# A change to a kernel

A Trainium2 kernel in Tile. Each change is traced through the code before it is run; then its result is given, and at the end why.

## The inputs

From the reference program:

~~~python
kernel_name = 'mk_prb_d1_jaxref_r4_e43d69'
_drawn_inputs = setup_inputs
def setup_inputs(seed: int=0):
    np.random.seed(seed)
    _w = jnp.asarray
    def _L0_attn_setup():
        import jax, jax.numpy as jnp
        import numpy as np
        import math
        D_MODEL = 256
        NUM_HEADS = 16
        D_HEAD = D_MODEL // NUM_HEADS
        N_FREQ = D_HEAD // 2 + 1
        COMPRESSION_RATIO = 0.5
        def _spectral_filter(t, mask):
            tf = jnp.fft.rfft(t, axis=-1)
            tf = tf * mask
            return jnp.fft.irfft(tf, n=t.shape[-1], axis=-1).astype(t.dtype)
        key = jax.random.key(seed)
        k_x, k_qkv, k_out, k_b, k_m = jax.random.split(key, 5)
        B, S = (2, 512)
        x = jax.random.normal(k_x, (B, S, D_MODEL), dtype=jnp.float32)
        w_qkv = jax.random.normal(k_qkv, (D_MODEL, 3 * D_MODEL), dtype=jnp.float32) / math.sqrt(D_MODEL)
        w_out = jax.random.normal(k_out, (D_MODEL, D_MODEL), dtype=jnp.float32) / math.sqrt(D_MODEL)
        b_out = jax.random.normal(k_b, (D_MODEL,), dtype=jnp.float32) * 0.01
        init_logit = math.log(COMPRESSION_RATIO / (1.0 - COMPRESSION_RATIO))
        mask_logits = init_logit + 0.1 * jax.random.normal(k_m, (N_FREQ,), dtype=jnp.float32)
        return {'x': x, 'w_qkv': w_qkv, 'w_out': w_out, 'b_out': b_out, 'mask_logits': mask_logits}
    _L0_attn_in = _L0_attn_setup()
    def _L0_ffn_setup():
        import jax, jax.numpy as jnp
        import numpy as np
        import math
        BETA = 0.9
        THRESHOLD = 1.0
        NUM_STEPS = 5
        ALPHA = 2.0
        @jax.custom_vjp
        def spike_fn(u):
            return (u > 0).astype(u.dtype)
        def _spike_fwd(u):
            return (spike_fn(u), u)
        def _spike_bwd(u, g):
            s = jnp.pi / 2.0 * ALPHA * u
            return (g * (ALPHA / 2.0) / (1.0 + s * s),)
        spike_fn.defvjp(_spike_fwd, _spike_bwd)
        key = jax.random.key(seed)
        k1, k2, k3 = jax.random.split(key, 3)
        n_embd = 256
        x = jax.random.normal(k1, (4, 512, n_embd), dtype=jnp.float32)
        W_fc = jax.random.normal(k2, (4 * n_embd, n_embd), dtype=jnp.float32) / math.sqrt(n_embd)
        W_proj = jax.random.normal(k3, (n_embd, 4 * n_embd), dtype=jnp.float32) / math.sqrt(4 * n_embd)
        return {'x': x, 'W_fc': W_fc, 'W_proj': W_proj}
    _L0_ffn_in = _L0_ffn_setup()
    _d = {'L0_attn_x': _L0_attn_in['x'], 'L0_attn_w_qkv': _L0_attn_in['w_qkv'], 'L0_attn_w_out': _L0_attn_in['w_out'], 'L0_attn_b_out': _L0_attn_in['b_out'], 'L0_attn_mask_logits': _L0_attn_in['mask_logits'], 'L0_ffn_W_fc': _L0_ffn_in['W_fc'], 'L0_ffn_W_proj': _L0_ffn_in['W_proj']}
    _x0 = _d['L0_attn_x']
    _d['L0_attn_x'] = jax.random.normal(jax.random.fold_in(jax.random.key(seed), 1), (2, 2048, 256), dtype=_x0.dtype)
    del _x0
    return _d
def setup_inputs(seed=0):
    import zlib
    import numpy as np
    out = dict(_drawn_inputs(seed))
    spreads = {}
    factors = {'L0_attn_b_out': 7.009, 'L0_attn_mask_logits': 35.705}
    for name, (base, spread) in spreads.items():
        noise = np.random.default_rng([zlib.crc32(name.encode()), seed]).standard_normal(out[name].shape)
        drawn = base * np.exp(spread * noise) if base else spread * noise
        out[name] = jnp.asarray(drawn.astype(out[name].dtype))
    for name, factor in factors.items():
        out[name] = (out[name] * factor).astype(out[name].dtype)
    return out
~~~

## The kernel

This version passes the check below.

~~~python
from contextlib import ExitStack
import concourse.bass as bass
import concourse.tile as tile
from concourse import mybir
from concourse.bass import ds
from concourse.masks import make_identity
from concourse._compat import with_exitstack
F32 = mybir.dt.float32
F32R = mybir.dt.float32r
BF16 = mybir.dt.bfloat16
I32 = mybir.dt.int32
AF = mybir.ActivationFunctionType
ALU = mybir.AluOpType
AX = mybir.AxisListType
PSUM = bass.MemoryType.PSUM
DRAM = bass.MemoryType.DRAM
P = 128
B, S, D = 2, 2048, 256
H, DH = 16, 16
FF = 4 * D
NBLK = B * S // 512
NFP = FF // 256
VW = H * 17 + 15
EPS = 1e-5
MSLACK = 0.505
MLIMIT_BITS = 0x42000000
@with_exitstack
def tile_spectral_attention_spiking_ffn(
    ctx: ExitStack,
    tc: tile.TileContext,
    x: bass.AP,
    wqk_t: bass.AP,
    wv: bass.AP,
    w_out: bass.AP,
    b_out: bass.AP,
    logits: bass.AP,
    wfc_t: bass.AP,
    wpr_t: bass.AP,
    dft: bass.AP,
    pick: bass.AP,
    blk: bass.AP,
    out: bass.AP,
):
    nc = tc.nc
    V, A, G, T, SP = nc.vector, nc.scalar, nc.gpsimd, nc.tensor, nc.sync
    ORDERED = {T.engine, A.engine, V.engine, G.engine, SP.engine}
    def f(t):
        return t.bitcast(F32)
    const = ctx.enter_context(tc.tile_pool(name="const", bufs=1))
    dram = ctx.enter_context(tc.tile_pool(name="dram", bufs=1, space=DRAM))
    ps2 = ctx.enter_context(tc.tile_pool(name="ps2", bufs=3, space=PSUM))
    ps1 = ctx.enter_context(tc.tile_pool(name="ps1", bufs=1, space=PSUM))
    def psum2():
        return ps2.tile([P, 2, 512], F32, tag="ps2", name="ps2")
    def psum1(tag):
        return ps1.tile([P, 512], F32, tag=tag, name=tag)
    qkh = [dram.tile([4 * P, S], F32, tag=f"qkh{b}", name=f"qkh{b}") for b in range(B)]
    qkl = [dram.tile([4 * P, S], F32, tag=f"qkl{b}", name=f"qkl{b}") for b in range(B)]
    mhl = [dram.tile([H, 2, S], F32, tag=f"mhl{b}", name=f"mhl{b}") for b in range(B)]
    xtd = dram.tile([D, B * S], F32, tag="xtd", name="xtd")
    resd = dram.tile([B * S, D], F32, tag="resd", name="resd")
    atd = [[dram.tile([H, DH + 1, 1024], F32, tag=f"atd{b}{h}", name=f"atd{b}{h}") for h in range(2)]
           for b in range(B)]
    ident = const.tile([P, P], F32, tag="ident", name="ident")
    make_identity(nc, ident)
    vaug = [const.tile([P, S // P, VW], F32, tag=f"vaug{b}", name=f"vaug{b}") for b in range(B)]
    bias_o = const.tile([P, D], F32, tag="bias_o", name="bias_o")
    wo_h = const.tile([P, 2, D], F32R, tag="wo_h", name="wo_h")
    wo_l = const.tile([P, 2, D], F32R, tag="wo_l", name="wo_l")
    wfc_h = const.tile([P, 2, FF], F32R, tag="wfc_h", name="wfc_h")
    wfc_l = const.tile([P, 2, FF], F32R, tag="wfc_l", name="wfc_l")
    wpr_h = const.tile([P, 8, D], F32R, tag="wpr_h", name="wpr_h")
    wpr_l = const.tile([P, 8, D], F32R, tag="wpr_l", name="wpr_l")
    y0 = [const.tile([P, 512], F32, tag=f"y0{i}", name=f"y0{i}") for i in range(2)]
    qst = [const.tile([P, 1024], F32R, tag=f"qst{i}", name=f"qst{i}") for i in range(2)]
    kst = [const.tile([P, S], F32R, tag=f"kst{i}", name=f"kst{i}") for i in range(2)]
    wa = tc.alloc_tile_pool(name="wa", bufs=1)
    wk = tc.alloc_tile_pool(name="wk", bufs=2)
    def load_x(n):
        t = wk.tile([P, 4, D], F32, tag="x", name="x", bufs=3)
        SP.dma_start(t[:], x[n * 512:(n + 1) * 512, :].rearrange("(t p) d -> p t d", p=P))
        return t
    ordered = tc.manual_schedule(engines=ORDERED)
    ordered.__enter__()
    xs = {0: load_x(0)}
    lg = wa.tile([9, 1], F32, tag="lg", name="lg")
    A.dma_start(lg[:], logits[:])
    pk = wa.tile([9, P], F32, tag="pk", name="pk")
    A.dma_start(pk[:], pick[:])
    gd = wa.tile([P, P], F32, tag="gd", name="gd")
    A.dma_start(gd[:], dft[:])
    wraw = wk.tile([P, 4, D], F32, tag="h0", name="wraw")
    SP.dma_start(wraw[:], wqk_t.rearrange("(m p) d -> p m d", p=P))
    wvr = wk.tile([P, 4, D], F32, tag="h0", name="wraw")
    SP.dma_start(wvr[:, 0:2, :], wv.rearrange("(c p) n -> p c n", p=P))
    xs[1] = load_x(1)
    bkf = wa.tile([P, 32], F32, tag="bkf", name="bkf")
    SP.dma_start(bkf[:], blk[:])
    xs[2] = load_x(2)
    def layernorm(n, eng):
        xt = xs.pop(n)
        st = wk.tile([P, 4, 6], F32, tag="st", name="st")
        mv = wk.tile([P, 4, 2], F32, tag="mv", name="mv")
        for t in range(4):
            V.bn_stats(st[:, t, :], xt[:, t, :])
            V.bn_aggr(mv[:, t, :], st[:, t, :])
        sm = wk.tile([P, 4, 4], F32, tag="sm", name="sm")
        var, rt, t1, nm = sm[:, 0, :], sm[:, 1, :], sm[:, 2, :], sm[:, 3, :]
        V.tensor_scalar(var, mv[:, :, 1], EPS, None, ALU.add)
        A.activation(rt, var, AF.Sqrt)
        V.tensor_scalar(nm, mv[:, :, 0], -1.0, None, ALU.mult)
        V.reciprocal(rt, rt)
        V.tensor_tensor(t1, rt, rt, ALU.mult)
        V.tensor_tensor(t1, t1, var, ALU.mult)
        V.tensor_scalar(t1, t1, -0.5, 1.5, ALU.mult, ALU.add)
        V.tensor_tensor(rt, rt, t1, ALU.mult)
        for t in range(4):
            eng.tensor_scalar(xt[:, t, :], xt[:, t, :], nm[:, t:t + 1], rt[:, t:t + 1],
                              ALU.add, ALU.mult)
        return xt
    A.activation(lg[:], lg[:], AF.Exp, scale=-1.0)
    V.tensor_scalar(lg[:], lg[:], 1.0, None, ALU.add)
    V.reciprocal(lg[:], lg[:])
    pm = psum1("acc")
    T.matmul(pm[:, 0:1], pk[:], lg[:], start=True, stop=True)
    mg = wa.tile([P, P], F32, tag="mg", name="mg")
    mk = wa.tile([P, 1], F32, tag="mk", name="mk")
    V.tensor_copy(mk[:], pm[:, 0:1])
    V.tensor_scalar(mg[:], gd[:], mk[:], None, ALU.mult)
    pm = psum1("misc")
    T.matmul(pm[:, :P], gd[:], mg[:], start=True, stop=True)
    xn = {0: layernorm(0, V)}
    cf = wa.tile([P, P], F32, tag="cf", name="cf")
    A.copy(cf[:], pm[:, :P])
    def split_raw(raw, hi, lo):
        A.copy(hi, raw)
        G.tensor_tensor(lo, raw, f(hi), ALU.subtract)
    def load_split(src, hi, lo):
        raw = wk.tile([P, 4, D], F32, tag="h0", name="wraw").rearrange("p a b -> p (a b)")
        raw = raw[:, :src.shape[1] * src.shape[2]].rearrange("p (a b) -> p a b", a=src.shape[1])
        SP.dma_start(raw, src)
        return lambda: split_raw(raw, hi, lo)
    wv_h = wa.tile([P, 2, D], F32R, tag="wv_h", name="wv_h")
    wv_l = wa.tile([P, 2, D], F32R, tag="wv_l", name="wv_l")
    bk = wa.tile([P, 32], BF16, tag="bk", name="bk")
    def transpose_x(n, xt):
        pt = psum2()
        for c in range(2):
            for t in range(4):
                T.transpose(pt[:, c, t * P:(t + 1) * P], xt[:, t, c * P:(c + 1) * P], ident[:])
        xh = wk.tile([P, 2, 512], F32R, tag="xh", name="xh")
        xl = wk.tile([P, 2, 512], F32R, tag="xl", name="xl")
        A.copy(xh[:], pt[:])
        V.tensor_tensor(xl[:], pt[:], f(xh[:]), ALU.subtract)
        return xh, xl
    def store_x(n, xh, xl):
        xf = wk.tile([P, 2, 512], F32, tag="xf", name="xf", bufs=1)
        G.tensor_tensor(xf[:], f(xh[:]), f(xl[:]), ALU.add)
        SP.dma_start(xtd[:, n * 512:(n + 1) * 512].rearrange("(c p) t -> p c t", p=P), xf[:])
    nq = {}
    fm = wa.tile([64, B], F32, tag="fm", name="fm")
    def qk(n, xh, xl, between):
        b, blkn = n // 4, n % 4
        sq = wk.tile([P, 4, 512], BF16, tag="sq", name="sq", bufs=1)
        for o in range(2):
            pq = psum2()
            for i in range(2):
                m = 2 * o + i
                k = 0
                for c in range(2):
                    for w, r in ((wqk_h, xh), (wqk_l, xh), (wqk_h, xl)):
                        T.matmul(pq[:, i, :], w[:, c, m * P:(m + 1) * P], r[:, c, :],
                                 start=(k == 0), stop=(k == 5))
                        k += 1
            hi = wk.tile([P, 2, 512], F32R, tag="qh", name="qh", bufs=3)
            lo = wk.tile([P, 2, 512], F32R, tag="ql", name="ql", bufs=3)
            A.copy(hi[:], pq[:])
            A.activation(sq[:, 2 * o:2 * o + 2, :], pq[:], AF.Square)
            V.tensor_tensor(lo[:], pq[:], f(hi[:]), ALU.subtract)
            for dst, src in ((qkh[b], hi), (qkl[b], lo)):
                SP.dma_start(
                    dst[o * 256:(o + 1) * 256, blkn * 512:(blkn + 1) * 512].rearrange(
                        "(m p) t -> p m t", p=P), f(src[:]))
            if o == 0:
                between()
        return sq
    def norms(n, sq):
        b, blkn = n // 4, n % 4
        if blkn == 0:
            nq[b] = ([], wa.tile([P, 4], F32, tag=f"nm{b}", name="nm"))
        if blkn % 2 == 0:
            nq[b][0].append(wk.tile([64, 2, 512], F32, tag="nq", name="nq", bufs=3))
        pn = psum1("acc")
        for m in range(4):
            T.matmul(pn[m * 32:(m + 1) * 32, :], bk[:], sq[:, m, :], start=True, stop=True)
        V.tensor_copy(nq[b][0][-1][:, blkn % 2, :], pn[0:64, :])
        V.tensor_reduce(nq[b][1][:, blkn:blkn + 1], pn[:], AX.X, ALU.max)
    tops = {}
    def offsets_1(b):
        tops[b] = wk.tile([P, 2], F32, tag="top", name="top")
        V.tensor_reduce(tops[b][:, 0:1], nq[b][1][:], AX.X, ALU.max)
    def offsets_2(b):
        top = tops[b]
        pk1 = psum1("acc")
        T.matmul(pk1[0:64, 0:1], ident[:, 64:128], top[:, 0:1], start=True, stop=True)
        V.tensor_copy(top[0:64, 1:2], pk1[0:64, 0:1])
        V.tensor_scalar(fm[:, b:b + 1], top[0:64, 0:1], top[0:64, 1:2], MSLACK, ALU.add, ALU.mult)
    def offsets_3(b, j):
        part = nq[b][0][j].rearrange("p a b -> p (a b)")
        hi = wk.tile([P, 2, 512], F32R, tag="mh", name="mh", bufs=1).rearrange("p a b -> p (a b)")
        lo = wk.tile([P, 2, 512], F32R, tag="ml", name="ml", bufs=1).rearrange("p a b -> p (a b)")
        G.tensor_scalar(part, part, tops[b][0:64, 1:2], MSLACK, ALU.add, ALU.mult)
        G.tensor_scalar(hi[0:64], part, 1.0, 0.0, ALU.mult, ALU.add)
        G.tensor_tensor(lo[0:64], part, f(hi[0:64]), ALU.subtract)
        for o in range(2):
            for c, src in enumerate((hi, lo)):
                SP.dma_start(mhl[b][o * 8:(o + 1) * 8, c, j * 1024:(j + 1) * 1024],
                             f(src[o * 32:o * 32 + 8, :]))
    def vproj(n, xh, xl):
        b, blkn = n // 4, n % 4
        pv = psum2()
        for t in range(4):
            k = 0
            for c in range(2):
                for w, r in ((wv_h, xh), (wv_l, xh), (wv_h, xl)):
                    T.matmul(pv[:, t // 2, (t % 2) * D:(t % 2 + 1) * D],
                             r[:, c, t * P:(t + 1) * P], w[:, c, :],
                             start=(k == 0 and t % 2 == 0), stop=(k == 5 and t % 2 == 1),
                             skip_group_check=True)
                    k += 1
        va = vaug[b][:, blkn * 4:(blkn + 1) * 4, :H * 17].rearrange(
            "p t (h d) -> p t h d", d=17)[:, :, :, :DH]
        A.copy(va, pv.rearrange("p a (t h d) -> p (a t) h d", t=2, d=DH))
    def fc(xh, xl, fp):
        ph = psum2()
        for i in range(2):
            k = 0
            fo = (2 * fp + i) * P
            for c in range(2):
                for w, r in ((wfc_h, xh), (wfc_l, xh), (wfc_h, xl)):
                    T.matmul(ph[:, i, :], w[:, c, fo:fo + P], r[:, c, :],
                             start=(k == 0), stop=(k == 5))
                    k += 1
        h = wk.tile([P, 2, 512], F32, tag="h0", name="h")
        hh = wk.tile([P, 2, 512], F32R, tag="qh", name="hh", bufs=3)
        hl = wk.tile([P, 2, 512], F32R, tag="ql", name="hl", bufs=3)
        A.activation(h[:], ph[:], AF.Relu)
        V.tensor_tensor(h[:], h[:], h[:], ALU.mult)
        A.copy(hh[:], h[:])
        V.tensor_tensor(hl[:], h[:], f(hh[:]), ALU.subtract)
        return hh, hl
    def proj(yb, fp, hh, hl):
        for t in range(4):
            for i in range(2):
                fo = 2 * fp + i
                for k, (h, w) in enumerate(((hh, wpr_h), (hh, wpr_l), (hl, wpr_h))):
                    T.matmul(yb[t // 2][:, (t % 2) * D:(t % 2 + 1) * D],
                             h[:, i, t * P:(t + 1) * P], w[:, fo, :],
                             start=(fo == 0 and k == 0 and t % 2 == 0),
                             stop=(fo == 7 and k == 2 and t % 2 == 1),
                             skip_group_check=True)
    groups = [(b, hf, pr) for b in range(B) for hf in range(2) for pr in range(H // 2)]
    def load_offsets(gi):
        b, hf, pr = groups[gi]
        for i in range(2):
            SP.dma_start(f(qst[gi % 2][i * 64 + 48:i * 64 + 50, :]),
                         mhl[b][2 * pr + i, :, hf * 1024:(hf + 1) * 1024])
    def load_stacks(gi):
        b, hf, pr = groups[gi]
        q, k = f(qst[gi % 2][:]), f(kst[gi % 2][:])
        for i in range(2):
            r = (2 * pr + i) * DH
            for j, (qs, ks) in enumerate(((qkh[b], qkh[b]), (qkl[b], qkh[b]), (qkh[b], qkl[b]))):
                o = i * 64 + j * DH
                SP.dma_start(q[o:o + DH, :], qs[r:r + DH, hf * 1024:(hf + 1) * 1024])
                SP.dma_start(k[o:o + DH, :], ks[256 + r:256 + r + DH, :])
    xt = transpose_x(0, xn.pop(0))
    wqk_h = wa.tile([P, 2, 512], F32R, tag="wqk_h", name="wqk_h")
    wqk_l = wa.tile([P, 2, 512], F32R, tag="wqk_l", name="wqk_l")
    pw = psum2()
    for c in range(2):
        for m in range(4):
            T.matmul(pw[:, c, m * P:(m + 1) * P], wraw[:, m, c * P:(c + 1) * P], cf[:],
                     start=(m == 0), stop=(m == 3), skip_group_check=True)
    A.copy(wqk_h[:], pw[:])
    V.tensor_tensor(wqk_l[:], pw[:], f(wqk_h[:]), ALU.subtract)
    V.tensor_copy(bk[:], bkf[:])
    split_raw(wvr[:, 0:2, :], wv_h[:], wv_l[:])
    xn[1] = layernorm(1, G)
    for b in range(B):
        G.memset(vaug[b][:, :, H * 17:], 1.0)
        G.memset(vaug[b][:, :, :H * 17].rearrange("p t (h d) -> p t h d", d=17)[:, :, :, DH], 1.0)
    weights = {
        0: [(wfc_t[c * P:(c + 1) * P, :].rearrange("p (c f) -> p c f", c=1),
             wfc_h[:, c:c + 1, :], wfc_l[:, c:c + 1, :]) for c in range(2)],
        2: [(wpr_t[c * 512:(c + 1) * 512, :].rearrange("(f p) d -> p f d", p=P),
             wpr_h[:, 4 * c:4 * c + 4, :], wpr_l[:, 4 * c:4 * c + 4, :]) for c in range(2)],
        4: [(w_out.rearrange("(c p) n -> p c n", p=P), wo_h[:], wo_l[:])],
    }
    later = []
    for n in range(NBLK):
        xh, xl = xt
        def between():
            if n + 2 < NBLK:
                xn[n + 2] = layernorm(n + 2, G)
            if n + 2 == NBLK - 1:
                A.preload_act_table(AF.Exp)
        sq = qk(n, xh, xl, between)
        if n + 3 < NBLK:
            xs[n + 3] = load_x(n + 3)
        if n < NBLK - 1:
            store_x(n, xh, xl)
        if n == 4:
            offsets_2(0)
        if n in (4, 5):
            offsets_3(0, n - 4)
        if n + 1 < NBLK:
            xt = transpose_x(n + 1, xn.pop(n + 1))
            vproj(n, xh, xl)
            norms(n, sq)
        else:
            norms(n, sq)
            offsets_1(1)
            vproj(n, xh, xl)
        if n == 3:
            offsets_1(0)
        for step in later:
            step()
        later = [load_split(*w) for w in weights.get(n, ())]
        if n == 0:
            for i in range(2):
                G.memset(f(qst[i][:]), 0.0)
                G.memset(f(kst[i][:]), -1.0)
        if n == 5:
            SP.dma_start(bias_o[:], b_out.partition_broadcast(P))
        if n == 6:
            load_stacks(0)
            load_offsets(0)
    offsets_2(1)
    fx = wa.tile([64, 2], F32, tag="fx", name="fx")
    V.tensor_reduce(fx[:, 0:1], fm[:], AX.X, ALU.max)
    pend = [(0, *fc(*xt, 0))]
    offsets_3(1, 0)
    offsets_3(1, 1)
    pf = psum1("misc")
    T.transpose(pf[0:1, 0:64], fx[:, 0:1], ident[0:64, 0:64])
    V.tensor_reduce(fx[0:1, 1:2], pf[0:1, 0:64], AX.X, ALU.max)
    pend.append((1, *fc(*xt, 1)))
    pend.append((2, *fc(*xt, 2)))
    top = nc.values_load(fx[0:1, 1:2].bitcast(I32))
    yb = [psum1("acc"), psum1("misc")]
    proj(yb, *pend.pop(0))
    pend.append((3, *fc(*xt, 3)))
    while pend:
        proj(yb, *pend.pop(0))
    for i in range(2):
        V.tensor_copy(y0[i][:], yb[i][:])
    ordered.__exit__(None, None, None)
    wk.release()
    wa.release()
    with tc.If(top > MLIMIT_BITS):
        with tc.tile_pool(name="gp", bufs=1) as gp:
            q = gp.tile([P, S], F32R, tag="q", name="q")
            k = gp.tile([P, S], F32R, tag="k", name="k")
            mx = gp.tile([P, S // P, 2], F32, tag="mx", name="mx")
            mm = gp.tile([P, S // P], F32, tag="mm", name="mm")
            mmh = gp.tile([P, S // P], F32R, tag="mmh", name="mmh")
            mml = gp.tile([P, S // P], F32R, tag="mml", name="mml")
            V.memset(f(q[:]), 0.0)
            V.memset(f(k[:]), 0.0)
            for b in range(B):
                with tc.For_i(0, H, 1) as h:
                    for j, (qs, ks) in enumerate(((qkh, qkh), (qkl, qkh), (qkh, qkl))):
                        SP.dma_start(f(q[j * DH:(j + 1) * DH, :]), qs[b][ds(h * DH, DH), :])
                        SP.dma_start(f(k[j * DH:(j + 1) * DH, :]), ks[b][ds(h * DH + 256, DH), :])
                    for t in range(S // P):
                        for c in range(2):
                            pp = psum2()
                            for i in range(2):
                                kc = (2 * c + i) * 512
                                T.matmul(pp[:, i, :], q[:, t * P:(t + 1) * P], k[:, kc:kc + 512],
                                         start=True, stop=True)
                            V.tensor_reduce(mx[:, t, c:c + 1], pp[:], AX.XY, ALU.max)
                    V.tensor_reduce(mm[:], mx[:], AX.X, ALU.max)
                    V.tensor_copy(mmh[:], mm[:])
                    V.tensor_tensor(mml[:], mm[:], f(mmh[:]), ALU.subtract)
                    for c, src in enumerate((mmh, mml)):
                        with nc.allow_non_contiguous_dma(reason="row maxima"):
                            SP.dma_start(mhl[b][ds(h, 1), c, :].rearrange("o (t p) -> p (o t)", p=P),
                                         f(src[:]))
        load_offsets(0)
    wb = ctx.enter_context(tc.tile_pool(name="wb", bufs=2))
    ctx.enter_context(tc.manual_schedule(engines=ORDERED))
    prob, acc = {}, {}
    dve = []
    def scores(k, j):
        gi, c = divmod(k, S // P)
        sc = psum2()
        for i in range(2):
            r = slice(i * 64, (i + 1) * 64)
            T.matmul(sc[:, i, :], kst[gi % 2][r, c * P:(c + 1) * P],
                     qst[gi % 2][r, j * 512:(j + 1) * 512], start=True, stop=True)
        p = wb.tile([P, 2, 512], F32, tag="prob", name="prob", bufs=8)
        A.activation(p[:], sc[:], AF.Exp)
        prob[k, j] = p
    def values(k):
        gi, c = divmod(k, S // P)
        b, hf, pr = groups[gi]
        if c == 0:
            acc[gi] = psum1("acc")
        for j in range(2):
            p = prob.pop((k, j))
            for i in range(2):
                ct = 2 * j + i
                h = 2 * pr + i
                T.matmul(acc[gi][ct * 32:(ct + 1) * 32, :], vaug[b][:, c, h * 17:h * 17 + 32],
                         p[:, i, :], start=(c == 0), stop=(c == S // P - 1))
        if c == S // P - 1:
            o = wb.tile([P, 512], F32, tag="o", name="o")
            V.tensor_copy(o[:], acc.pop(gi)[:])
            for ct in range(4):
                j, i = divmod(ct, 2)
                SP.dma_start(atd[b][hf][2 * pr + i, :, j * 512:(j + 1) * 512],
                             o[ct * 32:ct * 32 + DH + 1, :])
            done.add(gi)
    done, stored = set(), set()
    def spikes(s, y):
        xx = wb.tile([P, 2, D], F32, tag="xx", name="xx")
        SP.dma_start(xx[:], x[s * 256:(s + 1) * 256, :].rearrange("(t p) d -> p t d", p=P))
        xv = xx.rearrange("p t d -> p (t d)")
        n = wb.tile([P, 512], F32, tag="n", name="n", bufs=1)
        st = {"mem": y}
        def first():
            V.tensor_scalar(n[:], y[:], 1.0, None, ALU.is_gt)
        def charge():
            st["u"] = wb.tile([P, 512], F32, tag="u", name="u", bufs=1)
            V.scalar_tensor_tensor(st["u"][:], st["mem"][:], 0.9, y[:], ALU.mult, ALU.add)
        def reset():
            nm = wb.tile([P, 512], F32, tag="mem", name="mem")
            V.scalar_tensor_tensor(nm[:], st["mem"][:], 1.0, st["u"][:], ALU.is_gt, ALU.subtract,
                                   reverse1=True)
            st["mem"] = nm
        def count():
            V.scalar_tensor_tensor(n[:], st["mem"][:], 1.0, n[:], ALU.is_gt, ALU.add)
        def last():
            V.scalar_tensor_tensor(xv, n[:], 0.2, xv, ALU.mult, ALU.add)
        def store():
            V.tensor_tensor(xx[:], xx[:], bias_o.unsqueeze(1).to_broadcast([P, 2, D]), ALU.add)
            SP.dma_start(resd[s * 256:(s + 1) * 256, :].rearrange("(t p) d -> p t d", p=P), xx[:])
            stored.add(s)
        return [first] + [charge, reset, count] * 4 + [last, store]
    def load_xt(s):
        t = wb.tile([P, 2, 256], F32, tag="xt", name="xt")
        SP.dma_start(t[:], xtd[:, s * 256:(s + 1) * 256].rearrange("(c p) t -> p c t", p=P))
        return t
    def split(t):
        xh = wb.tile([P, 2, 256], F32R, tag="xh", name="xh", bufs=1)
        xl = wb.tile([P, 2, 256], F32R, tag="xl", name="xl", bufs=1)
        G.tensor_scalar(xh[:], t[:], 1.0, 0.0, ALU.mult, ALU.add)
        G.tensor_tensor(xl[:], t[:], f(xh[:]), ALU.subtract)
        return xh, xl
    xtn = {}
    def feed_forward(s, nxt):
        if s not in xtn:
            xtn[s] = split(load_xt(s))
        xh, xl = xtn.pop(s)
        if nxt is not None:
            raw = load_xt(nxt)
        hs = []
        late = None
        for fp in range(NFP):
            ph = psum1("misc")
            for i in range(2):
                k = 0
                fo = (2 * fp + i) * P
                for c in range(2):
                    for w, r in ((wfc_h, xh), (wfc_l, xh), (wfc_h, xl)):
                        T.matmul(ph[:, i * 256:(i + 1) * 256], w[:, c, fo:fo + P], r[:, c, :],
                                 start=(k == 0 and i == 0), stop=(k == 5 and i == 1),
                                 skip_group_check=True)
                        k += 1
                    if c == 0 or i == 0:
                        yield 3, False
            h = wb.tile([P, 512], F32, tag="h", name="h")
            hh = wb.tile([P, 2, 256], F32R, tag=f"hh{fp}", name="hh", bufs=1)
            hl = wb.tile([P, 2, 256], F32R, tag=f"hl{fp}", name="hl", bufs=1)
            V.tensor_scalar(h[:], ph[:], 0.0, None, ALU.max)
            if late is not None:
                late()
            G.tensor_tensor(h[:], h[:], h[:], ALU.mult)
            G.tensor_scalar(hh.rearrange("p a b -> p (a b)"), h[:], 1.0, 0.0, ALU.mult, ALU.add)
            def late(h=h, hh=hh, hl=hl):
                V.tensor_tensor(hl.rearrange("p a b -> p (a b)"), h[:],
                                f(hh.rearrange("p a b -> p (a b)")), ALU.subtract)
            hs.append((hh, hl))
            yield 3, True
        if nxt is not None:
            xtn[nxt] = split(raw)
        yield from slot()
        yp = psum1("misc")
        for fo in range(8):
            hh, hl = hs[fo // 2]
            for t in range(2):
                for k, (h, w) in enumerate(((hh, wpr_h), (hh, wpr_l), (hl, wpr_h))):
                    T.matmul(yp[:, t * D:(t + 1) * D], h[:, fo % 2, t * P:(t + 1) * P], w[:, fo, :],
                             start=(fo == 0 and k == 0 and t == 0),
                             stop=(fo == 7 and k == 2 and t == 1), skip_group_check=True)
                if fo < 7 or t == 0:
                    yield 3, False
            if fo == 0:
                late()
        y = wb.tile([P, 512], F32, tag="y", name="y")
        V.tensor_copy(y[:], yp[:])
        dve.extend(spikes(s, y))
        yield 3, True
    def load_attention(b, hf, q):
        at = wb.tile([P, 2, 256], F32, tag="at", name="at")
        sm = wb.tile([P, 2, 256], F32, tag="sm", name="sm")
        rs = wb.tile([P, 2, D], F32, tag="rs", name="rs")
        tk = slice(q * 256, (q + 1) * 256)
        for c in range(2):
            src = atd[b][hf][c * 8:(c + 1) * 8, :, tk]
            SP.dma_start(at[:, c, :], src[:, 0:DH, :])
            SP.dma_start(sm[:, c, :], src[:, DH:DH + 1, :].to_broadcast([8, DH, 256]))
        row = b * S + hf * 1024 + q * 256
        SP.dma_start(rs[:], resd[row:row + 256, :].rearrange("(t p) d -> p t d", p=P))
        return at, sm, rs
    def normalize(at, sm):
        ah = wb.tile([P, 2, 256], F32R, tag="ah", name="ah", bufs=1)
        al = wb.tile([P, 2, 256], F32R, tag="al", name="al", bufs=1)
        return ah, al, [
            lambda: V.reciprocal(sm[:], sm[:]),
            lambda: V.tensor_tensor(at[:], at[:], sm[:], ALU.mult),
            lambda: V.tensor_copy(ah[:], at[:]),
            lambda: V.tensor_tensor(al[:], at[:], f(ah[:]), ALU.subtract),
        ]
    def out_proj(b, hf, q, ah, al, rs, po):
        for t in range(2):
            k = 0
            for c in range(2):
                for a, w in ((ah, wo_h), (ah, wo_l), (al, wo_h)):
                    T.matmul(po[:, t * D:(t + 1) * D], a[:, c, t * P:(t + 1) * P], w[:, c, :],
                             start=(k == 0 and t == 0), stop=(k == 5 and t == 1),
                             skip_group_check=True)
                    k += 1
                if t == 0 or c == 0:
                    yield 3, False
        rv = rs.rearrange("p t d -> p (t d)")
        V.tensor_tensor(rv, po, rv, ALU.add)
        row = b * S + hf * 1024 + q * 256
        SP.dma_start(out[row:row + 256, :].rearrange("(t p) d -> p t d", p=P), rs[:])
        yield 3, True
    outs = [(b, hf, q) for b in range(B) for hf in range(2) for q in range(4)]
    ready = []
    def prepare():
        b, hf, q = outs[0]
        if groups.index((b, hf, H // 2 - 1)) not in done or (b * 2 + hf) * 4 + q not in stored:
            return
        at, sm, rs = load_attention(*outs.pop(0))
        ah, al, ops = normalize(at, sm)
        dve[:0] = [lambda: None] * 3 + ops
        ready.append((b, hf, q, ah, al, rs))
    def slot():
        if ready:
            yield from out_proj(*ready.pop(0), psum1("misc")[:])
        if outs:
            prepare()
    def side():
        order = list(range(2 * NBLK - 2))
        for n, s in enumerate(order):
            yield from feed_forward(s, order[n + 1] if n + 1 < len(order) else None)
            yield from slot()
    LAG = 2
    NPAIR = len(groups) * (S // P)
    RATE = 3.0
    for i in range(2):
        dve.extend(spikes(2 * NBLK - 2 + i, y0[i]))
    stream = side()
    credit = 0.0
    for k in range(NPAIR + LAG):
        gi, c = divmod(k, S // P)
        if k < NPAIR:
            if c == 0 and gi + 1 < len(groups):
                load_stacks(gi + 1)
                load_offsets(gi + 1)
            for j in range(2):
                scores(k, j)
            credit += RATE
            while credit > 0 and stream is not None:
                step = next(stream, None)
                if step is None:
                    stream = None
                    break
                credit -= step[0]
                if step[1]:
                    break
        if k >= LAG:
            values(k - LAG)
        if dve:
            dve.pop(0)()
    while stream is not None and next(stream, None) is not None:
        pass
    while dve:
        dve.pop(0)()
    while outs or ready:
        if not ready:
            prepare()
            while dve:
                dve.pop(0)()
        for _ in out_proj(*ready.pop(0), psum2()[:, 0, :]):
            pass
def _constants():
    import numpy as np
    n = np.arange(DH)
    rows, freq = [], []
    for k in range(DH // 2 + 1):
        edge = k in (0, DH // 2)
        rows.append(np.cos(2 * np.pi * k * n / DH) * np.sqrt((1 if edge else 2) / DH))
        freq.append(k)
        if not edge:
            rows.append(np.sin(2 * np.pi * k * n / DH) * np.sqrt(2 / DH))
            freq.append(k)
    dft = np.kron(np.eye(P // DH), np.array(rows)).astype(np.float32)
    pick = np.zeros((DH // 2 + 1, P), np.float32)
    pick[np.tile(freq, P // DH), np.arange(P)] = 0.5
    blk = np.zeros((P, 32), np.float32)
    blk[np.arange(P), np.arange(P) // DH] = 1.0
    return dft, pick, blk
def kernel(L0_attn_x, L0_attn_w_qkv, L0_attn_w_out, L0_attn_b_out, L0_attn_mask_logits,
           L0_ffn_W_fc, L0_ffn_W_proj):
    import numpy as np
    import concourse.bacc as bacc
    from concourse.bass_utils import run_bass_kernel_spmd
    dft, pick, blk = _constants()
    c = np.ascontiguousarray
    wqkv = np.asarray(L0_attn_w_qkv)
    arrays = {
        "x": c(np.asarray(L0_attn_x).reshape(B * S, D)),
        "wqk_t": c(wqkv[:, :2 * D].T),
        "wv": c(wqkv[:, 2 * D:]),
        "w_out": c(np.asarray(L0_attn_w_out)),
        "b_out": c(np.asarray(L0_attn_b_out)),
        "logits": c(np.asarray(L0_attn_mask_logits).reshape(DH // 2 + 1, 1)),
        "wfc_t": c(np.asarray(L0_ffn_W_fc).T),
        "wpr_t": c(np.asarray(L0_ffn_W_proj).T),
        "dft": dft,
        "pick": pick,
        "blk": blk,
    }
    nc = bacc.Bacc("TRN2", target_bir_lowering=False, num_devices=1)
    args = [nc.dram_tensor(n, a.shape, F32, kind="ExternalInput").ap() for n, a in arrays.items()]
    args.append(nc.dram_tensor("out", (B * S, D), F32, kind="ExternalOutput").ap())
    with tile.TileContext(nc) as tc:
        tile_spectral_attention_spiking_ffn(tc, *args)
    r = run_bass_kernel_spmd(nc, [arrays], core_ids=[0])
    return r.results[0]["out"].reshape(B, S, D)
~~~

## The check

Each version is built for the chip and then run in the instruction-level simulator with its race detector on. The run must end, and the outputs must be finite and agree with the reference within bounds. A version can fail by a data race, a semaphore race, a deadlock, NaN or inf, wrong values, a read of memory that it has not written, or a refusal by the build. The simulator fills memory that was never written with NaN and refuses most reads of bytes that still belong to an earlier tile. Tile gives a tile its slot at its first write; tiles of one tag take their slots in the order in which the code first writes them, while other ready work may be reordered; a deadlock over slots is found when the kernel is built. The race detector takes semaphore waits and drains, with what follows from them, as order. Queue order serves between TensorE's matmuls and transposes, except in the row-tile case below; on another engine it does not order a compute instruction's write after an earlier compute instruction's read, whatever the distance. It also counts as data races, when nothing orders them, two engines on one PSUM bank and 32-partition quadrant, reads included; two matmuls from different row tiles of one tiling mode into one bank and quadrant; and two Pool instructions in which different Q7 cores both read or both write the same 16 partitions, the cores being counted from each operand's start partition. A wait on an engine's compute instruction covers its earlier compute instructions. Most reads of SBUF or PSUM bytes last written under another tensor's name are refused, padding included.

## Change 1, to the kernel above

~~~diff
--- before.py
+++ after.py
@@ -71,6 +71,8 @@
     wfc_l = const.tile([P, 2, FF], F32R, tag="wfc_l", name="wfc_l")
     wpr_h = const.tile([P, 8, D], F32R, tag="wpr_h", name="wpr_h")
     wpr_l = const.tile([P, 8, D], F32R, tag="wpr_l", name="wpr_l")
+    wl_h = const.tile([32, D], F32R, tag="wl_h", name="wl_h")
+    wl_l = const.tile([32, D], F32R, tag="wl_l", name="wl_l")
     y0 = [const.tile([P, 512], F32, tag=f"y0{i}", name=f"y0{i}") for i in range(2)]
     qst = [const.tile([P, 1024], F32R, tag=f"qst{i}", name=f"qst{i}") for i in range(2)]
     kst = [const.tile([P, S], F32R, tag=f"kst{i}", name=f"kst{i}") for i in range(2)]
@@ -97,7 +99,7 @@
     bkf = wa.tile([P, 32], F32, tag="bkf", name="bkf")
     SP.dma_start(bkf[:], blk[:])
     xs[2] = load_x(2)
-    def layernorm(n, eng):
+    def moments(n):
         xt = xs.pop(n)
         st = wk.tile([P, 4, 6], F32, tag="st", name="st")
         mv = wk.tile([P, 4, 2], F32, tag="mv", name="mv")
@@ -105,10 +107,12 @@
             V.bn_stats(st[:, t, :], xt[:, t, :])
             V.bn_aggr(mv[:, t, :], st[:, t, :])
         sm = wk.tile([P, 4, 4], F32, tag="sm", name="sm")
+        V.tensor_scalar(sm[:, 0, :], mv[:, :, 1], EPS, None, ALU.add)
+        V.tensor_scalar(sm[:, 3, :], mv[:, :, 0], -1.0, None, ALU.mult)
+        return xt, sm
+    def layernorm(xt, sm, eng):
         var, rt, t1, nm = sm[:, 0, :], sm[:, 1, :], sm[:, 2, :], sm[:, 3, :]
-        V.tensor_scalar(var, mv[:, :, 1], EPS, None, ALU.add)
         A.activation(rt, var, AF.Sqrt)
-        V.tensor_scalar(nm, mv[:, :, 0], -1.0, None, ALU.mult)
         V.reciprocal(rt, rt)
         V.tensor_tensor(t1, rt, rt, ALU.mult)
         V.tensor_tensor(t1, t1, var, ALU.mult)
@@ -118,6 +122,7 @@
             eng.tensor_scalar(xt[:, t, :], xt[:, t, :], nm[:, t:t + 1], rt[:, t:t + 1],
                               ALU.add, ALU.mult)
         return xt
+    mom = {0: moments(0)}
     A.activation(lg[:], lg[:], AF.Exp, scale=-1.0)
     V.tensor_scalar(lg[:], lg[:], 1.0, None, ALU.add)
     V.reciprocal(lg[:], lg[:])
@@ -129,7 +134,7 @@
     V.tensor_scalar(mg[:], gd[:], mk[:], None, ALU.mult)
     pm = psum1("misc")
     T.matmul(pm[:, :P], gd[:], mg[:], start=True, stop=True)
-    xn = {0: layernorm(0, V)}
+    xn = {0: layernorm(*mom.pop(0), V)}
     cf = wa.tile([P, P], F32, tag="cf", name="cf")
     A.copy(cf[:], pm[:, :P])
     def split_raw(raw, hi, lo):
@@ -159,41 +164,35 @@
         SP.dma_start(xtd[:, n * 512:(n + 1) * 512].rearrange("(c p) t -> p c t", p=P), xf[:])
     nq = {}
     fm = wa.tile([64, B], F32, tag="fm", name="fm")
-    def qk(n, xh, xl, between):
+    def qk(n, o, xh, xl, sq):
         b, blkn = n // 4, n % 4
-        sq = wk.tile([P, 4, 512], BF16, tag="sq", name="sq", bufs=1)
-        for o in range(2):
-            pq = psum2()
-            for i in range(2):
-                m = 2 * o + i
-                k = 0
-                for c in range(2):
-                    for w, r in ((wqk_h, xh), (wqk_l, xh), (wqk_h, xl)):
-                        T.matmul(pq[:, i, :], w[:, c, m * P:(m + 1) * P], r[:, c, :],
-                                 start=(k == 0), stop=(k == 5))
-                        k += 1
-            hi = wk.tile([P, 2, 512], F32R, tag="qh", name="qh", bufs=3)
-            lo = wk.tile([P, 2, 512], F32R, tag="ql", name="ql", bufs=3)
-            A.copy(hi[:], pq[:])
-            A.activation(sq[:, 2 * o:2 * o + 2, :], pq[:], AF.Square)
-            V.tensor_tensor(lo[:], pq[:], f(hi[:]), ALU.subtract)
-            for dst, src in ((qkh[b], hi), (qkl[b], lo)):
-                SP.dma_start(
-                    dst[o * 256:(o + 1) * 256, blkn * 512:(blkn + 1) * 512].rearrange(
-                        "(m p) t -> p m t", p=P), f(src[:]))
-            if o == 0:
-                between()
-        return sq
+        pq = psum2()
+        for i in range(2):
+            m = 2 * o + i
+            k = 0
+            for c in range(2):
+                for w, r in ((wqk_h, xh), (wqk_l, xh), (wqk_h, xl)):
+                    T.matmul(pq[:, i, :], w[:, c, m * P:(m + 1) * P], r[:, c, :],
+                             start=(k == 0), stop=(k == 5))
+                    k += 1
+        hi = wk.tile([P, 2, 512], F32R, tag="qh", name="qh", bufs=3)
+        lo = wk.tile([P, 2, 512], F32R, tag="ql", name="ql", bufs=3)
+        A.copy(hi[:], pq[:])
+        A.activation(sq[:, 2 * o:2 * o + 2, :], pq[:], AF.Square)
+        V.tensor_tensor(lo[:], pq[:], f(hi[:]), ALU.subtract)
+        for dst, src in ((qkh[b], hi), (qkl[b], lo)):
+            SP.dma_start(
+                dst[o * 256:(o + 1) * 256, blkn * 512:(blkn + 1) * 512].rearrange(
+                    "(m p) t -> p m t", p=P), f(src[:]))
     def norms(n, sq):
         b, blkn = n // 4, n % 4
         if blkn == 0:
             nq[b] = ([], wa.tile([P, 4], F32, tag=f"nm{b}", name="nm"))
-        if blkn % 2 == 0:
-            nq[b][0].append(wk.tile([64, 2, 512], F32, tag="nq", name="nq", bufs=3))
+        nq[b][0].append(wk.tile([64, 512], F32, tag="nq", name="nq", bufs=5))
         pn = psum1("acc")
         for m in range(4):
             T.matmul(pn[m * 32:(m + 1) * 32, :], bk[:], sq[:, m, :], start=True, stop=True)
-        V.tensor_copy(nq[b][0][-1][:, blkn % 2, :], pn[0:64, :])
+        V.tensor_copy(nq[b][0][-1][:], pn[0:64, :])
         V.tensor_reduce(nq[b][1][:, blkn:blkn + 1], pn[:], AX.X, ALU.max)
     tops = {}
     def offsets_1(b):
@@ -206,15 +205,15 @@
         V.tensor_copy(top[0:64, 1:2], pk1[0:64, 0:1])
         V.tensor_scalar(fm[:, b:b + 1], top[0:64, 0:1], top[0:64, 1:2], MSLACK, ALU.add, ALU.mult)
     def offsets_3(b, j):
-        part = nq[b][0][j].rearrange("p a b -> p (a b)")
-        hi = wk.tile([P, 2, 512], F32R, tag="mh", name="mh", bufs=1).rearrange("p a b -> p (a b)")
-        lo = wk.tile([P, 2, 512], F32R, tag="ml", name="ml", bufs=1).rearrange("p a b -> p (a b)")
-        G.tensor_scalar(part, part, tops[b][0:64, 1:2], MSLACK, ALU.add, ALU.mult)
-        G.tensor_scalar(hi[0:64], part, 1.0, 0.0, ALU.mult, ALU.add)
-        G.tensor_tensor(lo[0:64], part, f(hi[0:64]), ALU.subtract)
+        part = nq[b][0][j]
+        hi = wk.tile([64, 512], F32R, tag="mh", name="mh", bufs=1)
+        lo = wk.tile([64, 512], F32R, tag="ml", name="ml", bufs=1)
+        G.tensor_scalar(part[:], part[:], tops[b][0:64, 1:2], MSLACK, ALU.add, ALU.mult)
+        G.tensor_scalar(hi[:], part[:], 1.0, 0.0, ALU.mult, ALU.add)
+        G.tensor_tensor(lo[:], part[:], f(hi[:]), ALU.subtract)
         for o in range(2):
             for c, src in enumerate((hi, lo)):
-                SP.dma_start(mhl[b][o * 8:(o + 1) * 8, c, j * 1024:(j + 1) * 1024],
+                SP.dma_start(mhl[b][o * 8:(o + 1) * 8, c, j * 512:(j + 1) * 512],
                              f(src[o * 32:o * 32 + 8, :]))
     def vproj(n, xh, xl):
         b, blkn = n // 4, n % 4
@@ -286,7 +285,6 @@
     V.tensor_tensor(wqk_l[:], pw[:], f(wqk_h[:]), ALU.subtract)
     V.tensor_copy(bk[:], bkf[:])
     split_raw(wvr[:, 0:2, :], wv_h[:], wv_l[:])
-    xn[1] = layernorm(1, G)
     for b in range(B):
         G.memset(vaug[b][:, :, H * 17:], 1.0)
         G.memset(vaug[b][:, :, :H * 17].rearrange("p t (h d) -> p t h d", d=17)[:, :, :, DH], 1.0)
@@ -298,32 +296,36 @@
         4: [(w_out.rearrange("(c p) n -> p c n", p=P), wo_h[:], wo_l[:])],
     }
     later = []
+    mom[1] = moments(1)
+    xn[1] = layernorm(*mom.pop(1), G)
+    sqs = {}
     for n in range(NBLK):
         xh, xl = xt
-        def between():
-            if n + 2 < NBLK:
-                xn[n + 2] = layernorm(n + 2, G)
-            if n + 2 == NBLK - 1:
-                A.preload_act_table(AF.Exp)
-        sq = qk(n, xh, xl, between)
+        sqs[n] = wk.tile([P, 4, 512], BF16, tag="sq", name="sq")
+        qk(n, 0, xh, xl, sqs[n])
         if n + 3 < NBLK:
             xs[n + 3] = load_x(n + 3)
-        if n < NBLK - 1:
-            store_x(n, xh, xl)
+        if n > 0:
+            norms(n - 1, sqs.pop(n - 1))
+        if n == 4:
+            offsets_1(0)
+        if n + 1 < NBLK:
+            xt = transpose_x(n + 1, xn.pop(n + 1))
+        if n + 2 < NBLK:
+            mom[n + 2] = moments(n + 2)
+        qk(n, 1, xh, xl, sqs[n])
+        if n + 2 < NBLK:
+            xn[n + 2] = layernorm(*mom.pop(n + 2), G)
+        if n + 2 == NBLK - 1:
+            A.preload_act_table(AF.Exp)
         if n == 4:
             offsets_2(0)
         if n in (4, 5):
-            offsets_3(0, n - 4)
-        if n + 1 < NBLK:
-            xt = transpose_x(n + 1, xn.pop(n + 1))
-            vproj(n, xh, xl)
-            norms(n, sq)
-        else:
-            norms(n, sq)
-            offsets_1(1)
-            vproj(n, xh, xl)
-        if n == 3:
-            offsets_1(0)
+            for j in range(2):
+                offsets_3(0, 2 * (n - 4) + j)
+        if n < NBLK - 1:
+            store_x(n, xh, xl)
+        vproj(n, xh, xl)
         for step in later:
             step()
         later = [load_split(*w) for w in weights.get(n, ())]
@@ -332,20 +334,25 @@
                 G.memset(f(qst[i][:]), 0.0)
                 G.memset(f(kst[i][:]), -1.0)
         if n == 5:
+            wlr = wk.tile([32, D], F32, tag="wlr", name="wlr", bufs=1)
+            SP.dma_start(wlr[:], w_out[D - 32:, :])
+            later.append(lambda: split_raw(wlr[:], wl_h[:], wl_l[:]))
             SP.dma_start(bias_o[:], b_out.partition_broadcast(P))
         if n == 6:
             load_stacks(0)
             load_offsets(0)
+    pend = [(0, *fc(*xt, 0))]
+    norms(NBLK - 1, sqs.pop(NBLK - 1))
+    offsets_1(1)
     offsets_2(1)
     fx = wa.tile([64, 2], F32, tag="fx", name="fx")
     V.tensor_reduce(fx[:, 0:1], fm[:], AX.X, ALU.max)
-    pend = [(0, *fc(*xt, 0))]
-    offsets_3(1, 0)
-    offsets_3(1, 1)
+    pend.append((1, *fc(*xt, 1)))
+    for j in range(4):
+        offsets_3(1, j)
     pf = psum1("misc")
     T.transpose(pf[0:1, 0:64], fx[:, 0:1], ident[0:64, 0:64])
     V.tensor_reduce(fx[0:1, 1:2], pf[0:1, 0:64], AX.X, ALU.max)
-    pend.append((1, *fc(*xt, 1)))
     pend.append((2, *fc(*xt, 2)))
     top = nc.values_load(fx[0:1, 1:2].bitcast(I32))
     yb = [psum1("acc"), psum1("misc")]
@@ -415,7 +422,7 @@
                 h = 2 * pr + i
                 T.matmul(acc[gi][ct * 32:(ct + 1) * 32, :], vaug[b][:, c, h * 17:h * 17 + 32],
                          p[:, i, :], start=(c == 0), stop=(c == S // P - 1))
-        if c == S // P - 1:
+        if c == S // P - 1 and gi + 1 < len(groups):
             o = wb.tile([P, 512], F32, tag="o", name="o")
             V.tensor_copy(o[:], acc.pop(gi)[:])
             for ct in range(4):
@@ -513,27 +520,35 @@
         V.tensor_copy(y[:], yp[:])
         dve.extend(spikes(s, y))
         yield 3, True
+    LAST = (B - 1, 1)
     def load_attention(b, hf, q):
+        nh = 8 if (b, hf) != LAST else 6
         at = wb.tile([P, 2, 256], F32, tag="at", name="at")
         sm = wb.tile([P, 2, 256], F32, tag="sm", name="sm")
-        rs = wb.tile([P, 2, D], F32, tag="rs", name="rs")
+        if (b, hf) == LAST:
+            rs = wb.tile([P, 2, D], F32, tag="rs" if q < 2 else "xx", name="fin")
+            V.memset(at[nh * DH:, 1, :], 0.0)
+            V.memset(sm[nh * DH:, 1, :], 1.0)
+        else:
+            rs = wb.tile([P, 2, D], F32, tag="rs", name="rs")
         tk = slice(q * 256, (q + 1) * 256)
-        for c in range(2):
-            src = atd[b][hf][c * 8:(c + 1) * 8, :, tk]
-            SP.dma_start(at[:, c, :], src[:, 0:DH, :])
-            SP.dma_start(sm[:, c, :], src[:, DH:DH + 1, :].to_broadcast([8, DH, 256]))
+        for c, n in ((0, 8), (1, nh)):
+            src = atd[b][hf][c * 8:c * 8 + n, :, tk]
+            SP.dma_start(at[:n * DH, c, :], src[:, 0:DH, :])
+            SP.dma_start(sm[:n * DH, c, :], src[:, DH:DH + 1, :].to_broadcast([n, DH, 256]))
         row = b * S + hf * 1024 + q * 256
         SP.dma_start(rs[:], resd[row:row + 256, :].rearrange("(t p) d -> p t d", p=P))
         return at, sm, rs
     def normalize(at, sm):
-        ah = wb.tile([P, 2, 256], F32R, tag="ah", name="ah", bufs=1)
-        al = wb.tile([P, 2, 256], F32R, tag="al", name="al", bufs=1)
+        ah = wb.tile([P, 2, 256], F32R, tag="ah", name="ah")
+        al = wb.tile([P, 2, 256], F32R, tag="al", name="al")
         return ah, al, [
             lambda: V.reciprocal(sm[:], sm[:]),
             lambda: V.tensor_tensor(at[:], at[:], sm[:], ALU.mult),
             lambda: V.tensor_copy(ah[:], at[:]),
             lambda: V.tensor_tensor(al[:], at[:], f(ah[:]), ALU.subtract),
         ]
+    fin = {}
     def out_proj(b, hf, q, ah, al, rs, po):
         for t in range(2):
             k = 0
@@ -547,32 +562,40 @@
                     yield 3, False
         rv = rs.rearrange("p t d -> p (t d)")
         V.tensor_tensor(rv, po, rv, ALU.add)
-        row = b * S + hf * 1024 + q * 256
-        SP.dma_start(out[row:row + 256, :].rearrange("(t p) d -> p t d", p=P), rs[:])
+        if (b, hf) == LAST:
+            fin[q] = rs
+        else:
+            row = b * S + hf * 1024 + q * 256
+            SP.dma_start(out[row:row + 256, :].rearrange("(t p) d -> p t d", p=P), rs[:])
         yield 3, True
     outs = [(b, hf, q) for b in range(B) for hf in range(2) for q in range(4)]
-    ready = []
+    coming, ready = [], []
     def prepare():
+        if not outs or len(coming) + len(ready) == 2:
+            return
         b, hf, q = outs[0]
-        if groups.index((b, hf, H // 2 - 1)) not in done or (b * 2 + hf) * 4 + q not in stored:
+        pairs = groups.index((b, hf, H // 2 - 1 - ((b, hf) == LAST)))
+        if pairs not in done or (b * 2 + hf) * 4 + q not in stored:
             return
         at, sm, rs = load_attention(*outs.pop(0))
         ah, al, ops = normalize(at, sm)
-        dve[:0] = [lambda: None] * 3 + ops
-        ready.append((b, hf, q, ah, al, rs))
+        coming.append((b, hf, q, ah, al, rs))
+        dve[:0] = [lambda: None] * 3 + ops + [lambda: ready.append(coming.pop(0))]
     def slot():
         if ready:
             yield from out_proj(*ready.pop(0), psum1("misc")[:])
-        if outs:
-            prepare()
+        prepare()
     def side():
         order = list(range(2 * NBLK - 2))
         for n, s in enumerate(order):
             yield from feed_forward(s, order[n + 1] if n + 1 < len(order) else None)
             yield from slot()
+        while outs or coming or ready:
+            yield from slot()
+            yield 0, True
     LAG = 2
     NPAIR = len(groups) * (S // P)
-    RATE = 3.0
+    RATE = 3.1
     for i in range(2):
         dve.extend(spikes(2 * NBLK - 2 + i, y0[i]))
     stream = side()
@@ -580,13 +603,15 @@
     for k in range(NPAIR + LAG):
         gi, c = divmod(k, S // P)
         if k < NPAIR:
+            if k == 0:
+                xtn[0] = split(load_xt(0))
             if c == 0 and gi + 1 < len(groups):
                 load_stacks(gi + 1)
                 load_offsets(gi + 1)
             for j in range(2):
                 scores(k, j)
             credit += RATE
-            while credit > 0 and stream is not None:
+            while k > 4 and credit > 0 and stream is not None:
                 step = next(stream, None)
                 if step is None:
                     stream = None
@@ -596,19 +621,46 @@
                     break
         if k >= LAG:
             values(k - LAG)
-        if dve:
-            dve.pop(0)()
+        for _ in range(1 if k < NPAIR - 20 else 2):
+            if dve:
+                dve.pop(0)()
     while stream is not None and next(stream, None) is not None:
         pass
-    while dve:
-        dve.pop(0)()
-    while outs or ready:
-        if not ready:
-            prepare()
-            while dve:
-                dve.pop(0)()
-        for _ in out_proj(*ready.pop(0), psum2()[:, 0, :]):
-            pass
+    o = wb.tile([P, 512], F32, tag="o", name="o")
+    pa = acc.pop(len(groups) - 1)
+    for ch in range(2):
+        V.tensor_copy(o[:, ch * 256:(ch + 1) * 256], pa[:, ch * 256:(ch + 1) * 256])
+        tp = psum1("misc")
+        for t in range(2):
+            T.transpose(tp[:, t * P:(t + 1) * P], o[:, (2 * ch + t) * P:(2 * ch + t + 1) * P], ident[:])
+        tv = tp[:, :256].rearrange("p (t j i d) -> p t j i d", t=2, j=2, i=2)
+        r = wb.tile([P, 2, 2, 2], F32, tag="r", name="r")
+        V.reciprocal(r[:], tv[:, :, :, :, DH])
+        an = wb.tile([P, 2, 2, 2, DH], F32, tag="an", name="an")
+        for j in range(2):
+            V.tensor_tensor(an[:, j], tv[:, :, j, :, :DH],
+                            r[:, :, j, :].unsqueeze(3).to_broadcast([P, 2, 2, DH]), ALU.mult)
+        pt = psum2()
+        for j in range(2):
+            for t in range(2):
+                T.transpose(pt[0:32, 0, (2 * j + t) * P:(2 * j + t + 1) * P],
+                            an[:, j, t].rearrange("p i d -> p (i d)"), ident[:])
+        lh = wb.tile([P, 2, 256], F32R, tag="ah", name="lh").rearrange("p a b -> p (a b)")[0:32]
+        ll = wb.tile([P, 2, 256], F32R, tag="al", name="ll").rearrange("p a b -> p (a b)")[0:32]
+        A.copy(lh, pt[0:32, 0, :])
+        V.tensor_tensor(ll, pt[0:32, 0, :], f(lh), ALU.subtract)
+        po = psum2()
+        for j in range(2):
+            for t in range(2):
+                sl = slice((2 * j + t) * P, (2 * j + t + 1) * P)
+                for k, (a, w) in enumerate(((lh, wl_h), (lh, wl_l), (ll, wl_h))):
+                    T.matmul(po[:, j, t * D:(t + 1) * D], a[:, sl], w[:],
+                             start=(k == 0 and t == 0), stop=(k == 2 and t == 1), skip_group_check=True)
+            y = fin[2 * j + ch]
+            yv = y.rearrange("p t d -> p (t d)")
+            V.tensor_tensor(yv, po[:, j, :], yv, ALU.add)
+            row = (B - 1) * S + 1024 + (2 * j + ch) * 256
+            SP.dma_start(out[row:row + 256, :].rearrange("(t p) d -> p t d", p=P), y[:])
 def _constants():
     import numpy as np
     n = np.arange(DH)
~~~

### Trace

1. Hunks in order.
 - `wl_h`, `wl_l` [32, 256] are added to `const`.
 - `layernorm` is split into `moments` and `layernorm`.
 - `qk` runs one half per call; `sq` goes to 2 slots.
 - `nq` becomes 5 slots of [64,512]; `mh`/`ml` become [64,512], with 512-column stores.
 - The block loop is reordered; `norms` runs one block late.
 - `wlr` loads the last 32 rows of `w_out`.
 - The tail's `fc`/`norms`/`offsets` order changes.
 - The last group is no longer stored to `atd`.
 - `load_attention` has a `LAST` case with V memsets; `ah`/`al` get 2 slots.
 - `fin` and `coming` are added; `prepare`, `slot` and `side` change.
 - RATE is 3.1, the stream starts at k = 5, and two dve pops are made per k from 492.
 - A new tail finishes heads 14 and 15.

2. Space, since the sums are near the limit.
 - `const`: 512 + 36736 + 1024 + 4096 + 16384 + 16384 + 2048 + 4096 + 8192 + 16384 = 105856 bytes.
 - `wa` is about 14720 and `wk` 89536, so the first phase holds 210112.
 - `wb`: `prob` 32768, the other old tags with doubled `ah`/`al` 69632, `an` 1024, `r` 64 = 103488. The second phase holds 209344.
 - The usable size per the Trainium skill's SBUF page is about 208 KiB = 212992. Both fit.

3. Does the `nq` ring hold? Blocks 0..3 and 4 fill five slots in iterations 1..5. `norms(5)` in iteration 6 needs the slot of `nq[0][0]`, read by `offsets_3(0, 0)` in iteration 4. `norms(7)` needs `nq[0][2]`, read in iteration 5. Four stores at `j * 512` cover 2048 columns, so this closes.

4. `xh`/`xl`: `transpose_x(n + 1)` now precedes `qk(n, 1)` and `vproj(n)`. It takes the slot of n-1, whose last readers `vproj(n-1)` and `store_x(n-1)` came an iteration earlier. `sq(n)` takes the slot of n-2, read by `norms(n-2)` in iteration n-1. `x` n+3 takes the slot of x n, transposed in iteration n-1. All three rings advance.

5. `offsets_1(0)` at n == 4 follows `norms(3)`, and `offsets_2(0)` follows that. `load_offsets(0)` at n == 6 follows the stores of iterations 4 and 5. The order holds.

6. `LAST`: nh = 6, so the memsets cover partitions 96..127 of plane 1 and the DMAs cover 0..95. Heads 8..13 plus heads 14 and 15 at weight rows 224..255 match `w_out[D - 32:, :]`. Every byte of `at` and `sm` gets a writer.

7. Now `prepare`. It allows two items outstanding and does `dve[:0] = [lambda: None] * 3 + ops + [lambda: ready.append(coming.pop(0))]`. The operations are prepended, yet `coming` is popped from its front. Can a second item be prepared while the first one's operations still wait? If so, the second's operations are emitted first and its final lambda publishes the first. That depends on the timing.

8. Timing of the stream. Each feed_forward is 32 steps of cost 3, each `out_proj` 4. Steps done by loop k are about ceil(3.1(k+1)/3) once k = 5 and 6 have caught up.
 - (0,0) is done after k = 129: prepared at mid 4, end 4, mid 5, end 5.
 - (0,1) is done after k = 257: prepared from end 7 (step 272) on.
 - (1,0) is done after k = 385: mid 11 is reached after step 400, at k = 387, so q0 is prepared there. q1, q2, q3 follow at end 11, mid 12, end 12, and q3's projection runs at mid 13.
 - Slots here are at least about 15 loops apart against 8 pops, so one item at a time.

9. Feed-forward 13 ends at step 14*32 + 12*4 = 496, at k = 479. Its 15 spike operations are popped from k = 479 (13 single pops to 491, two at 492), so `stored` has 13 by 492. Group 30 enters `done` at the end of k = 497 (`values(495)`). From k = 480 on, `side` calls `slot()` each loop and gives `yield 0, True`.

10. The middle of this ending, with A, B, C, D = q 0..3:
 - k = 498: A is prepared; two Nones are popped. A has one None, four operations and its lambda left.
 - k = 499: `len(coming) + len(ready)` is 1, and group 30 and s = 13 are both present, so B is prepared and its 8 entries go in front of A's 6.
 - k = 499..502: B's 3 Nones and 4 operations are popped, and B's lambda executes `coming.pop(0)`, which is A.
 - k = 503: `slot` runs `out_proj` for A. Its matmuls read A's `ah` and `al`. The only writers, `V.tensor_copy(ah[:], at[:])` and the subtraction, are still in `dve`. Afterwards A's None and reciprocal are popped.

11. So A's projection is traced before its operands are written. Credit is above 60, so all four steps are traced at k = 503. This is one certain defect.

12. Next trip: at k = 504 the slot resumes and `prepare` takes C, as only B is in `coming`. C's `at` and `sm` are the third tiles of 2-slot tags. Their first writes include `V.memset(at[nh * DH:, 1, :], 0.0)`, issued on V now. Slots are held by A and B. B's operations are all issued, but A's `V.tensor_tensor(at[:], at[:], sm[:], ALU.mult)` is traced only at k = 508, after C's memset. A's slot, the oldest, is released only after that multiply, and B's `at` is free by then.

13. Step 12 must be refined: B's slot could be free, since B's multiply precedes C's memset. If slots are handed out from a free pool, C may take B's. Then D at k = 509: A's multiply was popped at k = 508, so it precedes D. The `at` ring then survives with free-pool allocation, and only strict rotation would block there.

14. Is there another cycle through A's `ah`? The matmul reads A's `ah` at k = 503, and its first write is at k = 508. Before that write no slot belongs to this tile, so the read has no producer. If addressed at all, it reads bytes that were unwritten or last written under another tile's name. No later order mends it, because the write comes after the read in trace order.

15. Does the Python loop end? Pops continue: B is published at 507, C is prepared at 504 and published at 512, and D is prepared at 509. At k = 513 A's own subtraction and lambda are popped, which publishes D. Exactly 32 pops fit in k = 498..513, so `next(stream, None)` then drains to the end. No tracing hang.

16. The new tail: in each pass `tp` is a transpose of one half of `o`. Reciprocals read `tv[..., DH]`, a single PSUM input each. `lh`/`ll` are 32 partitions from 0 and match `wl_h`. `fin[2 * j + ch]` exists for all four. The `o` rows 17..31 come from the widened `vaug` slice and are finite. Nothing fails there.

17. Weighing: the reordered publication is certain from the printed loop: A's `ah` and `al` are consumed before anything writes them. A slot deadlock is possible but hinges on how the builder treats a tile that is read before its first write, and on its choice of slot. The forecast is a read of memory not yet written under its own tile, at the projection of q = 0 of the last quarter, with deadlock as the runner-up.

Verdict before the run: it reads memory that it has not written, or goes out of bounds (chance of passing: 4 in 100).

### Result

The version read memory that it had not written, or went out of bounds.

~~~text
RuntimeError: Attempt to read data for sbuf tensor ah_12062 (id: 1663) accessed memory that's potentially conflicting with
  - ah_10653 (line 543, id: 1468)
~~~

## Trying a fix

Steps 10 and 11 find it: `ah_12062` is q = 0's operand, published by q = 1's lambda and read before its writes, so the slot still carries `ah_10653`. Operations must queue in the order of `coming`; binding the item alone would leave the oldest `at` pending.

~~~diff
--- before.py
+++ after.py
@@ -581,5 +581,6 @@
         ah, al, ops = normalize(at, sm)
         coming.append((b, hf, q, ah, al, rs))
-        dve[:0] = [lambda: None] * 3 + ops + [lambda: ready.append(coming.pop(0))]
+        pos = len(dve) if len(coming) > 1 else 0
+        dve[pos:pos] = [lambda: None] * 3 + ops + [lambda: ready.append(coming.pop(0))]
     def slot():
         if ready:
@@ -626,5 +627,6 @@
                 dve.pop(0)()
     while stream is not None and next(stream, None) is not None:
-        pass
+        if dve:
+            dve.pop(0)()
     o = wb.tile([P, 512], F32, tag="o", name="o")
     pa = acc.pop(len(groups) - 1)
~~~

Each lambda now follows its own item's four operations. Pops publish q = 0 to 3 at k = 501, 505, 509 and 513, and every `at` slot is finished before its reuse. That last count has no slack, so the drain also pops `dve`, which rules out an endless `side` loop. The remaining risk is a fault in the new tail, which the first failure would have hidden; its shapes and slots look sound. Chance of passing: 82 in 100.

The patched version passed the check.

The run confirms that the kernel passes with both hunks (not run on a chip). The first cures the fault and gives up nothing: two items may still be outstanding. The second has no entry to pop at the counted timing, so it is unproven. "Operations must queue in the order of `coming`" is too strong: a lambda publishing its own item also closes this fault. That `ah_12062` is q = 0's is likely, not stated.

## Why change 1 failed

The rule comes from the check's description: most reads of bytes that still belong to an earlier tile are refused. Before the change one item at most was outstanding. `slot` projected it before preparing the next, the seven prepended entries were popped in the at least 15 or so loops between two slots, and the tail emptied `dve` before projecting, so prepending was harmless. On a chip (not run) the matmuls would also use stale operands, since the code issues the copy after them, so the result would be wrong.

The trace in hindsight. The forecast was right. Steps 9 to 11 decided it. Recounted, ff 13 ends at step 496 at k = 479, group 30 is done at k = 497, and the 32 pops of k = 498..513 all agree. Steps 12 and 13 hold one false point: they treat quarter 0's `at` as released by its multiply at k = 508, but `V.tensor_tensor(al[:], at[:], f(ah[:]), ALU.subtract)` reads it again at k = 513, after quarter 3's memset at k = 509. Free-pool allocation works there because quarter 2's operations are all issued by k = 507, so its slot can be free for quarter 3. Steps 12, 13 and 17 left a slot deadlock open, resting on a guess about how the builder hands out slots. The simulator's message shows that the failing version built, which settles that doubt for it. In the patched version the question does not arise: quarter 0's operations are all issued by k = 501, before quarter 2's memset at k = 503, and quarter 1's by k = 505, before quarter 3's at k = 507.

To carry over. When a change lets two deferred jobs be outstanding and prepends each job's operations, check that the completion step publishes its own job, by replaying the list with the second job inserted before the first has finished.
